# A change to a kernel

A Trainium2 kernel in raw Bass. Each change is traced through the code before it is run; then its result is given, and at the end why.

## The inputs

From the reference program:

~~~python
kernel_name = 'mk_seq_postln_d1_jaxref_r8_3d1109'
~~~

The reference program's inputs, by name, type and shape:

~~~text
L0_attn_x: float32 [4, 256, 256]
L0_attn_w_in: float32 [1280, 256]
L0_attn_w_out: float32 [256, 256]
L0_ffn_gate_w: float32 [64, 256]
L0_ffn_experts_w1: float32 [64, 176, 256]
L0_ffn_experts_w2: float32 [64, 256, 176]
L0_ffn_shared_gate_up: float32 [704, 256]
L0_ffn_shared_down: float32 [256, 352]
~~~

## The kernel

This version passes the check below. Parts that the changes do not touch are left out, as marked.

~~~python
from contextlib import ExitStack
import concourse.bass as bass
from concourse import mybir
P = 128
F32 = mybir.dt.float32
BF16 = mybir.dt.bfloat16
U32 = mybir.dt.uint32
I32 = mybir.dt.int32
ALU = mybir.AluOpType
ACT = mybir.ActivationFunctionType
AX_X = mybir.AxisListType.X
B, S, D = 4, 256, 256
T = B * S
TT = T // P
TB = S // P
DC = D // P
HEADS, HD, CHUNK = 16, 16, 64
E, I, K = 64, 176, 6
IH = I // 2
SI = 2 * I
SM = [128, 128, 96]
UNITS = [(n, b * S, (b + 1) * S) for b in range(B) for n in range(3)]
RMS_EPS, LN_EPS = 1.1920928955078125e-07, 1e-5
W = DC * S
LANE = 2 * HEADS
PMIN, PMAX = 1e-6, 1e6
XC, XV, XI, XS, XW = D, D + E, D + E + 8, D + E + 14, D + E + 16
TOP = 2 * E * P
MISS = 8192.0
CHOSEN = 1024.0
BIG = 3.0e38
U = 8
UP = U // 2
WP = 12
GROUPS = [1, 1] + [2] * 13 + [1] * 4
IA, IB = P, I - P
ODD = 64
HP = 2 * P + P
G = 4
ONE, ALL = 16, 16 * TT
NEAR = [1, 2, 4, 6]
NEAR_END = 10
FIELD = 4
EARLY = 2
C_ID, C_TRI, C_ONE = 0, 128, 256
C_BASE = 384
C_OWN = C_BASE + E
C_IDS = C_OWN + E
C_HS = C_IDS + TT * 8
C_HX = C_HS + DC * LANE
C_TWO, C_EPS, C_RMS = C_HX + 2 * P, C_HX + 2 * P + 1, C_HX + 2 * P + 2
C_NEAR = C_HX + 2 * P + 4
C_FIELD = C_NEAR + 4
C_END = C_FIELD + 4
KQ, KK, KV, KA, KG = 0, 1, 2, 3, 4
BK, BV, BA, BG = 1, 2, 3, 4
QIN = (0, 6, 7, 4)
QOUT = (0, 0, 6, 4)
def build(nc, x_tok, x_t, w_in, w_out, gate, w1, w2, gu, down, const, out):
    rows_dram = nc.dram_tensor("slot_rows", [E * P, XW], F32).ap()
    part_dram = nc.dram_tensor("part_rows", [T * K, D], F32).ap()
    with ExitStack() as ctx:
        def sb(name, shape, dt=F32):
            return ctx.enter_context(nc.sbuf_tensor(name, shape, dt))
        def sem(name):
            return ctx.enter_context(nc.semaphore(name))
        bank = [ctx.enter_context(nc.psum_tensor(f"bank{i}", [P, 512], F32)) for i in range(8)]
        cst = sb("cst", [P, C_END])
        xtok = sb("xtok", [P, TT, D])
        drop = sb("drop", [P, P], BF16)
        xT = sb("xT", [P, B, DC, S])
        win = sb("win", [P, 5, DC, D])
        wout = sb("wout", [P, DC, D])
        gatew = sb("gatew", [P, DC, E])
        guw = sb("guw", [P, DC, 2 * SI])
        downw = sb("downw", [P, 3, D])
        tri = sb("tri", [P, P], BF16)
        ones = sb("ones", [P, P], BF16)
        shared_mem = sb("shared_mem", [P, 18 * W])
        (av0, av1, kk0, kk1, vv0, vv1, gg0, gg1, og0, og1, pref, wk, st, yT) = [
            shared_mem[:, i * W:(i + 1) * W] for i in range(14)]
        qn = [shared_mem[:, (14 + b) * W:(15 + b) * W] for b in range(B)]
        av, kk, vv, gg, og = (av0, av1), (kk0, kk1), (vv0, vv1), (gg0, gg1), (og0, og1)
        sq = (kk1, vv1, gg1, og1)
        xgT, hT, ysb = [shared_mem[:, i * U * D:(i + 1) * U * D].rearrange("p (u d) -> p u d", u=UP if i < 2 else U)
                        for i in range(3)]
        heads = sb("heads", [P, W])
        msq = sb("msq", [P, S])
        rsq = sb("rsq", [P, S])
        res = sb("res", [P, TB, D])
        bst = sb("bst", [P, TB, 6])
        mv = sb("mv", [P, TB, 2])
        rstd = sb("rstd", [P, TB])
        x1 = sb("x1", [P, TT, XW])
        base = sb("base", [P, TT, D])
        x1T = sb("x1T", [P, DC, T])
        top = sb("top", [P, TB, 8])
        ntop = sb("ntop", [P, TB])
        left = sb("left", [P, TB, E])
        mask = sb("mask", [P, TT, E], BF16)
        ex = sb("ex", [P, TB, K])
        place_v = sb("place_v", [P, TT, E])
        gap = sb("gap", [P, TB, E])
        slot = sb("slot", [P, TT * K], U32)
        sg = [sb(f"sg{i}", [P, 512]) for i in range(2)]
        hsh = sb("hsh", [P, 3, T])
        w1s = sb("w1s", [P, WP - 4, 2 * DC * I])
        w2s = sb("w2s", [P, WP - 4, 3 * D])
        N1, N2 = 2 * DC * I, 3 * D
        inner = hsh[:].rearrange("p n t -> p (n t)")
        spare = [xT[:].rearrange("p b c s -> p (b c s)"), win[:].rearrange("p k c n -> p (k c n)"),
                 inner[:, 0:N1 + N2], inner[:, N1 + N2:2 * (N1 + N2)]]
        w1r = [w1s[:, u, :] for u in range(WP - 4)] + [m[:, 0:N1] for m in spare]
        w2r = [w2s[:, u, :] for u in range(WP - 4)] + [m[:, N1:N1 + N2] for m in spare]
        TD = TT * D
        parts = [xtok[:].rearrange("p t d -> p (t d)"), xT[:].rearrange("p b c s -> p (b c s)"),
                 win[:].rearrange("p k c n -> p (k c n)")[:, 0:TD], hsh[:].rearrange("p n t -> p (n t)")[:, 0:TD],
                 shared_mem[:, 3 * U * D:3 * U * D + TD]]
        parts.append(parts[0])
        xg = sb("xg", [P, U, XW])
        same = sb("same", [P, G, 8])
        found = sb("found", [P, G])
        den = sb("den", [P, TB])
        two = sb("two", [P, 1])
        wts = sb("wts", [P, E])
        rid = sb("rid", [P, E], U32)
        fmv = sb("fmv", [P, TT, 2])
        fstd = sb("fstd", [P, TT])
        fshift = sb("fshift", [P, TT])
        cnt = sb("cnt", [P, E])
        meta = sb("meta", [1, 1], I32)
        ends = sb("ends", [P, 16])
        end = sb("end", [16, 1])
        far_c = sb("far_c", [16, 1])
        far_n = sb("far_n", [16, 1], I32)
        near_c = sb("near_c", [16, len(NEAR)])
        near_s = sb("near_s", [16, 1])
        near_n = sb("near_n", [16, 1], I32)
        over_w = sb("over_w", [P, TT, E])
        over_z = sb("over_z", [P, TT * K], U32)
        over_f = sb("over_f", [P, TT, K])
        ident = cst[:, C_ID:C_ID + P]
        x_loaded = [sem(f"x_loaded{b}") for b in range(B)]
        k_loaded = [sem(f"k_loaded{i}") for i in range(5)]
        loaded = [sem(f"loaded{i}") for i in range(8)]
        LX, LWOUT, LGATE, LGU, LDN, LCST, LDN2, LX0 = range(8)
        warm = sem("warm")
        zero_ready = sem("zero_ready")
        rows_zeroed = sem("rows_zeroed")
        tri_ready = sem("tri_ready")
        q_ready = sem("q_ready")
        q_squared = sem("q_squared")
        q_copied = sem("q_copied")
        sumsq_ready = sem("sumsq_ready")
        msq_ready = sem("msq_ready")
        rsq_ready = sem("rsq_ready")
        qscale_ready = sem("qscale_ready")
        qn_ready = sem("qn_ready")
        a_made = sem("a_made")
        k_made = sem("k_made")
        v_made = sem("v_made")
        g_made = sem("g_made")
        a_kept = sem("a_kept")
        k_kept = sem("k_kept")
        v_kept = sem("v_kept")
        g_kept = sem("g_kept")
        kv_ready = sem("kv_ready")
        gated_q_ready = sem("gated_q_ready")
        gated_v_ready = sem("gated_v_ready")
        y_ready = sem("y_ready")
        attn_ready = sem("attn_ready")
# ... lines 172 to 183 left out
        slot_ready = sem("slot_ready")
        scattered = [sem(f"scattered{k}") for k in range(6)]
        sh_gu_ready = sem("sh_gu_ready")
        sh_silu_ready = sem("sh_silu_ready")
        sh_h_ready = sem("sh_h_ready")
        sh_y_ready = sem("sh_y_ready")
        sh_y_used = sem("sh_y_used")
        cnt_ready = sem("cnt_ready")
        meta_ready = sem("meta_ready")
# ... lines 193 to 197 left out
        landed = sem("landed")
        w_ready = [sem(f"w_ready{u}") for u in range(WP)]
        xg_ready = [sem(f"xg_ready{u}") for u in range(UP)]
        put = [sem(f"put{u}") for u in range(U)]
        found_ready = sem("found_ready")
        xt_ready = sem("xt_ready")
        xt_copied = sem("xt_copied")
        h_ready = sem("h_ready")
        silu_ready = sem("silu_ready")
        ymm_ready = sem("ymm_ready")
        y_copied = sem("y_copied")
        routed_done = sem("routed_done")
        over_zero = sem("over_zero")
# ... lines 211 to 229 left out
        def _(sp):
# ... lines 231 to 246 left out
            def load_weights(j):
                sp.dma_start(w1r[j % WP], w1[j * P:(j + 1) * P, :]).then_inc(w_ready[j % WP], 16)
                sp.dma_start(w2r[j % WP], w2[j * P:(j + 1) * P, :]).then_inc(w_ready[j % WP], 16)
            def load_rows(j):
                u = 2 * j % U
                sp.dma_start(xg[:, u:u + 2, :], rows_dram[2 * j * P:2 * (j + 1) * P, :].rearrange("(n p) w -> p n w", p=P)
                             ).then_inc(xg_ready[j % UP], 16)
            for j in range(WP - 2):
                if j == WP - 4:
                    for made in (a_made, k_made, v_made, g_made):
                        sp.wait_ge(made, B)
                load_weights(j)
            need = {}
            def load_need(k):
                lowest = sum(1 << FIELD * g for g in range(len(NEAR)))
                word = sp.value_load(near_n[8 + k:9 + k, 0:1], min_val=lowest, max_val=lowest * (ALL // ONE))
                for g in range(len(NEAR)):
                    field = word << FIELD if g == 0 else word >> FIELD * (g - 1)
                    need[k, g] = sp.to_reg(field & (15 * ONE))
            def wait_slots(j):
                if j == 0:
# ... lines 268 to 270 left out
                    for k in range(2):
                        sp.wait_ge(scattered[k], ALL)
                if j == 2:
                    load_need(4)
                    load_need(5)
                if j in NEAR:
                    for k in range(2, min(2 * j + 2, K)):
                        sp.wait_ge(scattered[k], need[k, NEAR.index(j)])
                if j == NEAR_END:
                    for k in range(2, K):
                        sp.wait_ge(scattered[k], ALL)
            for j in range(UP):
                wait_slots(j)
                load_rows(j)
            for j in range(UP, E // 2):
                sp.wait_ge(xt_ready, j - UP + 1)
                sp.wait_ge(found_ready, (2 * (j - UP) + 1) // G + 1)
                wait_slots(j)
                load_rows(j)
                if WP - 2 <= j + 2 < E // 2:
                    if j + 2 < WP:
                        sp.wait_ge(sh_y_used, TT)
                    else:
                        sp.wait_ge(ymm_ready, j + 2 - WP + 1)
                    load_weights(j + 2)
            sp.wait_ge(meta_ready, 1)
            over = sp.value_load(meta[0:1, 0:1], min_val=0, max_val=1)
            with sp.If(over > 0):
                sp.wait_ge(ymm_ready, E // 2)
                with sp.Fori(0, E // 2) as n:
                    sp.dma_start(w1r[0], w1[bass.ds(n * P, P), :]).then_inc(over_loaded, 16)
                    sp.dma_start(w2r[0], w2[bass.ds(n * P, P), :]).then_inc(over_loaded, 16)
                    sp.wait_ge(over_ymm, 2 * TT * n + 2 * TT)
                    sp.sem_inc(sp_turn, 1)
                sp.wait_ge(routed_done, 1)
            rows = part_dram.rearrange("(k p t) d -> k p (t d)", k=K, p=P)
            sp.wait_ge(far_known, 1)
            sp.wait_ge(ymm_ready, E // 2 - WP + 4)
            for k in range(K):
                if k < EARLY:
                    sp.wait_ge(landed, sp.value_load(far_n[k:k + 1, 0:1], min_val=1, max_val=E))
                else:
                    for e in range(E - K + k - (U - 1 if k == EARLY else 0), E - K + k + 1):
                        sp.wait_ge(put[e % U], 16 * (e // U + 1))
                if k == K - 1:
                    sp.wait_ge(parts_used, 1)
                for h in range(2 if k == K - 1 else 1):
                    n = TD // 2 if k == K - 1 else TD
                    sp.dma_start(parts[k][:, h * n:(h + 1) * n], rows[k][:, h * n:(h + 1) * n]
                                 ).then_inc(parts_loaded[k + h], 16)
            for t in range(TT):
                if t < TT - 1:
                    sp.wait_ge(fin_ready, t + 1)
                else:
                    sp.wait_ge(fin_last, 1)
                sp.dma_start(out[t * P:(t + 1) * P, :], base[:, t, :]).then_inc(out_stored, 16)
            sp.wait_ge(out_stored, 16 * TT)
        @block.gpsimd
        def _(pool):
            nc.gpsimd.memset(xg[:], 0.0).then_inc(zero_ready, 1)
            last_slot = pool.to_reg(E * P - 1)
            last_row = pool.to_reg(T * K - 1)
            def gates(b):
                i = b % 2
                pool.wait_ge(k_kept, b + 1)
                pool.wait_ge(v_kept, b + 1)
                nc.gpsimd.tensor_tensor(kk[i], kk[i], vv[i], ALU.mult).then_inc(kv_ready, 1)
                pool.wait_ge(g_kept, 2 * b + 2)
                nc.gpsimd.tensor_tensor(og[i], og[i], vv[i], ALU.mult).then_inc(gated_v_ready, 1)
                pool.wait_ge(qn_ready, 1 if b == 0 else B)
                nc.gpsimd.tensor_tensor(gg[i], gg[i], qn[b], ALU.mult).then_inc(gated_q_ready, 1)
            def spread(t, k):
                n = t * K + k
                nc.gpsimd.indirect_dma_start(rows_dram, bass.IndirectOffsetOnAxis(ap=slot[:, n:n + 1], axis=0),
                                             x1[:, t, :], None, bounds_check=last_slot, oob_is_err=False
                                             ).then_inc(scattered[k], 16)
            gates(0)
            gates(1)
            pool.wait_ge(rows_zeroed, 16)
            LOW = 4
            pool.wait_ge(slot_ready, 1)
            for k in range(K):
                spread(0, k)
            for k in range(LOW):
                spread(1, k)
            pool.wait_ge(slot_ready, 2)
            for k in range(LOW):
                spread(2, k)
                spread(3, k)
            for t in (1, 2):
                for k in range(LOW, K):
                    spread(t, k)
            pool.wait_ge(slot_ready, 3)
            for k in range(LOW):
                spread(4, k)
                spread(5, k)
            spread(3, LOW)
            pool.wait_ge(slot_ready, B)
            for k in range(LOW):
                spread(6, k)
                spread(7, k)
            for t in range(4, TT):
                spread(t, LOW)
            for t in range(3, TT):
                spread(t, LOW + 1)
            def put_rows(e):
                pool.wait_ge(found_ready, e // G + 1)
                pool.wait_ge(y_copied, e + 1)
                nc.gpsimd.indirect_dma_start(part_dram, bass.IndirectOffsetOnAxis(ap=rid[:, e:e + 1], axis=0),
                                             ysb[:, e % U, :], None, bounds_check=last_row, oob_is_err=False
                                             ).then_inc(put[e % U], 16)
            for e in range(E):
                put_rows(e)
            pool.sem_inc(put_issued, 1)
            for u in range(U):
                pool.wait_ge(put[u], 16 * (E // U))
            pool.wait_ge(meta_ready, 1)
            over = pool.value_load(meta[0:1, 0:1], min_val=0, max_val=1)
            with pool.If(over > 0):
                pool.wait_ge(over_zidx, 5)
                nc.gpsimd.memset(ysb[:, 0, :], 0.0).then_inc(over_zero, 1)
                pool.wait_ge(over_zero, 1)
                for n in range(TT * K):
                    nc.gpsimd.indirect_dma_start(part_dram, bass.IndirectOffsetOnAxis(ap=over_z[:, n:n + 1], axis=0),
                                                 ysb[:, 0, :], None, bounds_check=T * K - 1, oob_is_err=False
                                                 ).then_inc(over_step, 16)
                pool.wait_ge(over_step, 16 * TT * K)
                pool.wait_ge(over_added, E * (TT + 1))
            pool.sem_inc(routed_done, 1)
        @block.scalar
        def _(act):
            for b in range(B):
                act.dma_start(xT[:, b], x_t[b].rearrange("p (c t) -> p c t", c=DC)).then_inc(x_loaded[b], 16)
            act.wait_ge(warm, 2)
            nc.scalar.activation(fstd[:, 0:1], fstd[:, 1:2], ACT.Sigmoid)
            def square_q(b):
                act.wait_ge(q_copied, b + 1)
                nc.scalar.activation(sq[b], qn[b], ACT.Square).then_inc(q_squared, 1)
            def root_q(r, n):
                act.wait_ge(loaded[LCST], 16)
                act.wait_ge(sumsq_ready, n)
                nc.scalar.activation(msq[r, :], bank[5][r, 0:S], ACT.Sqrt, bias=cst[r, C_RMS:C_RMS + 1]).then_inc(msq_ready, 1)
            def keep_a(b):
                if b >= 2:
                    act.wait_ge(y_ready, b - 1)
                act.wait_ge(a_made, b + 1)
                nc.scalar.activation(av[b % 2][:], bank[BA][:], ACT.Sigmoid, bias=two[:]).then_inc(a_kept, 1)
            def free_kvg(b):
                if b == 1:
                    act.wait_ge(sumsq_ready, B)
                if b >= 2:
                    act.wait_ge(y_ready, b - 1)
            def keep_k(b):
                free_kvg(b)
                act.wait_ge(k_made, b + 1)
                nc.scalar.activation(kk[b % 2][:], bank[BK][:], ACT.Tanh).then_inc(k_kept, 1)
            def keep_v(b):
                free_kvg(b)
                act.wait_ge(v_made, b + 1)
                nc.scalar.activation(vv[b % 2][:], bank[BV][:], ACT.Copy).then_inc(v_kept, 1)
            def keep_g(b):
                free_kvg(b)
                act.wait_ge(g_made, b + 1)
                nc.scalar.activation(gg[b % 2][:], bank[BG][:], ACT.Sigmoid).then_inc(g_kept, 1)
                nc.scalar.activation(og[b % 2][:], bank[BG][:], ACT.Sigmoid, scale=-1.0).then_inc(g_kept, 1)
            def root(b):
                act.wait_ge(var_ready, b + 1)
                if b > 0:
                    act.wait_ge(x1_ready, b)
                nc.scalar.activation(rstd[:], mv[:, :, 1], ACT.Sqrt, bias=cst[:, C_EPS:C_EPS + 1]).then_inc(rstd_ready, 1)
            def keep_x1t(b):
                act.wait_ge(x1t_ready, b + 1)
                nc.scalar.activation(x1T[:, :, b * S:(b + 1) * S],
                                     bank[6][:].rearrange("p (c t) -> p c t", c=DC), ACT.Copy).then_inc(x1t_copied, 1)
            def power(b):
                act.wait_ge(ntop_ready, b + 1)
                for i in range(TB):
                    t = b * TB + i
                    nc.scalar.activation(x1[:, t, XC:XC + E], bank[5][:, i * E:(i + 1) * E], ACT.Exp, bias=ntop[:, i:i + 1])
                    ins = nc.scalar.activation(ex[:, i, :], top[:, i, 0:K], ACT.Exp, bias=ntop[:, i:i + 1],
                                               accum_out=x1[:, t, XS:XS + 1])
                ins.then_inc(exp_ready, 1)
            def shared_gate(n):
                m = SM[n % 3]
                act.wait_ge(sh_gu_ready, 2 * n + 1)
                if n >= 2:
                    act.wait_ge(sh_h_ready, n - 1)
                w = UNITS[n][2] - UNITS[n][1]
                nc.scalar.activation(sg[n % 2][0:m, 0:w], bank[1 + n % 2][0:m, 0:w], ACT.Silu).then_inc(sh_silu_ready, 1)
            keep_a(0)
            keep_k(0)
# ... lines 462 to 479 left out
            keep_k(2)
            root(1)
            keep_x1t(1)
            keep_v(3)
            power(1)
            keep_k(3)
            keep_a(3)
            keep_g(3)
            root(2)
            shared_gate(0)
            keep_x1t(2)
            shared_gate(1)
            shared_gate(2)
            power(2)
            shared_gate(3)
            shared_gate(4)
            root(3)
            shared_gate(5)
            shared_gate(6)
            keep_x1t(3)
            shared_gate(7)
            power(3)
            shared_gate(8)
            shared_gate(9)
            shared_gate(10)
            shared_gate(11)
            def silu(j):
                act.wait_ge(h_ready, j + 1)
                if j >= UP:
                    act.wait_ge(ymm_ready, j - UP + 1)
                nc.scalar.activation(hT[:, j % UP, 0:HP], bank[2 + j % 2][:, 0:HP], ACT.Silu).then_inc(silu_ready, 1)
            def weigh_y(e):
                act.wait_ge(found_ready, e // G + 1)
                if e >= U:
                    act.wait_ge(put[e % U], 16 * (e // U))
                    act.sem_inc(landed, 1)
                act.wait_ge(ymm_ready, e // 2 + 1)
                nc.scalar.activation(ysb[:, e % U, :], bank[4 + e % 4][:, 0:D], ACT.Copy,
                                     scale=wts[:, e:e + 1]).then_inc(y_copied, 1)
            firsts = [sum(GROUPS[:g]) for g in range(len(GROUPS) + 1)]
            for s in range(1, len(GROUPS) + 2):
                if s <= len(GROUPS):
                    for j in range(firsts[s - 1], firsts[s]):
                        silu(j)
                if s >= 2:
                    for e in range(2 * firsts[s - 2], 2 * firsts[s - 1]):
                        weigh_y(e)
            for u in range(U):
                act.wait_ge(put[u], 16 * (E // U))
                act.sem_inc(landed, 1)
            act.wait_ge(meta_ready, 1)
            over = act.value_load(meta[0:1, 0:1], min_val=0, max_val=1)
            with act.If(over > 0):
                with act.Fori(0, E // 2) as n:
                    for i in range(2):
                        for t in range(TT):
                            act.wait_ge(over_h, 2 * TT * n + i * TT + t + 1)
                            nc.scalar.activation(hT[:, 0, 0:HP], bank[2][:, 0:HP], ACT.Silu).then_inc(over_silu, 1)
            def root_f(g):
                act.wait_ge(fvar_ready, g + 1)
                nc.scalar.activation(fstd[:, g * TB:(g + 1) * TB], fmv[:, g * TB:(g + 1) * TB, 1], ACT.Sqrt,
                                     bias=cst[:, C_EPS:C_EPS + 1]).then_inc(fstd_ready, 1)
            def scale_f(t):
                act.wait_ge(scale_ready, t // TB + 1)
                nc.scalar.activation(base[:, t, :], base[:, t, :], ACT.Identity, bias=fshift[:, t:t + 1],
                                     scale=fstd[:, t:t + 1]).then_inc(fin_ready, 1)
# ... lines 546 to 552 left out
        def _(pe):
            mm, tp = nc.tensor.matmul, nc.tensor.transpose
            def project(out, kind, b):
                for c2 in range(DC):
                    for c in range(DC):
                        last = mm(out[:, c2 * S:(c2 + 1) * S], win[:, kind, c, c2 * P:(c2 + 1) * P],
                                  xT[:, b, c, :], start=(c == 0), stop=(c == DC - 1))
                return last
            def sum_squares(b):
                pe.wait_ge(q_squared, b + 1)
                for c in range(DC):
                    last = mm(bank[5][b * LANE:(b + 1) * LANE, 0:S],
                              cst[:, C_HS + c * LANE:C_HS + (c + 1) * LANE],
                              sq[b][:, c * S:(c + 1) * S], start=(c == 0), stop=(c == DC - 1))
                last.then_inc(sumsq_ready, 1)
            def spread_scale(b):
                r = slice(b * LANE, (b + 1) * LANE)
                for c in range(DC):
                    last = mm(bank[QOUT[b]][:, c * S:(c + 1) * S], cst[r, C_HX + c * P:C_HX + (c + 1) * P],
                              rsq[r, :], start=True, stop=True)
                last.then_inc(qscale_ready, 1)
            def kind(b, bk, k, kept, made):
                if b == 0:
                    pe.wait_ge(k_loaded[k], 16)
                else:
                    pe.wait_ge(kept, 2 * b if kept is g_kept else b)
                project(bank[bk], k, b).then_inc(made, 1)
            A_KIND, K_KIND = (BA, KA, a_kept, a_made), (BK, KK, k_kept, k_made)
            V_KIND, G_KIND = (BV, KV, v_kept, v_made), (BG, KG, g_kept, g_made)
            def attend(b):
                pe.wait_ge(y_ready, b + 1)
                if b == 0:
                    pe.wait_ge(loaded[LWOUT], 16)
                    pe.wait_ge(q_copied, 3)
                else:
                    pe.wait_ge(attn_used, b)
                for i in range(TB):
                    for c in range(DC):
                        last = mm(bank[7][:, i * D:(i + 1) * D], yT[:, c * S + i * P:c * S + (i + 1) * P],
                                  wout[:, c, :], start=(c == 0), stop=(c == DC - 1))
                last.then_inc(attn_ready, 1)
            def turn_x1(b):
                pe.wait_ge(x1_ready, b + 1)
                if b > 0:
                    pe.wait_ge(x1t_copied, b)
                else:
                    pe.wait_ge(qn_ready, 3)
                for i in range(TB):
                    for c in range(DC):
                        last = tp(bank[6][:, c * S + i * P:c * S + (i + 1) * P],
                                  x1[:, b * TB + i, c * P:(c + 1) * P], ident)
                last.then_inc(x1t_ready, 1)
            def logits(b):
                pe.wait_ge(x1t_copied, b + 1)
                if b == 0:
                    pe.wait_ge(loaded[LGATE], 16)
                    pe.wait_ge(msq_ready, 2)
                else:
                    pe.wait_ge(exp_ready, b)
                for i in range(TB):
                    for c in range(DC):
                        last = mm(bank[5][:, i * E:(i + 1) * E], x1T[:, c, b * S + i * P:b * S + (i + 1) * P],
                                  gatew[:, c, :], start=(c == 0), stop=(c == DC - 1))
                last.then_inc(logit_ready, 1)
            def ranks(b):
                pe.wait_ge(mask_ready, b + 1)
                if b == 0:
                    pe.wait_ge(tri_ready, 3)
                    pe.wait_ge(qn_ready, B)
                else:
                    pe.wait_ge(rank_used, b)
                for i in range(TB):
                    tile = b * TB + i
                    o = bank[0][:, i * E:(i + 1) * E]
                    mm(o, tri[:], mask[:, tile, :], start=True, stop=False)
                    for k in range(tile):
                        mm(o, ones[:], mask[:, k, :], start=False, stop=False)
                    last = mm(o, drop[:], mask[:, tile, :], start=False, stop=True)
                last.then_inc(rank_ready, 1)
            def shared_up(u, part):
# ... lines 633 to 646 left out
                for c in range(DC):
                    last = mm(bank[1 + 2 * part + u % 2][0:m, 0:t1 - t0], guw[:, c, col:col + m], x1T[:, c, t0:t1],
                              start=(c == 0), stop=(c == DC - 1))
                last.then_inc(sh_gu_ready, 1)
            def shared_both(u):
                shared_up(u, 0)
                shared_up(u, 1)
            def shared_down(t):
# ... lines 655 to 660 left out
                if t >= 2:
                    pe.wait_ge(sh_y_used, t - 1)
                for n, m in enumerate(SM):
                    last = mm(bank[6 + t % 2][:, 0:D], hsh[0:m, n, t * P:(t + 1) * P], downw[0:m, n, :],
                              start=(n == 0), stop=(n == 2))
                last.then_inc(sh_y_ready, 1)
            def queries(b):
                if b == 0:
                    pe.wait_ge(k_loaded[KQ], 16)
                pe.wait_ge(x_loaded[b], 16)
                if b == B - 1:
                    pe.wait_ge(g_kept, 2)
                project(bank[QIN[b]], KQ, b).then_inc(q_ready, 1)
# ... lines 674 to 739 left out
            pe.wait_ge(ends_ready, 1)
            tp(bank[0][0:16, 0:P], ends[:], ident).then_inc(ends_turned, 1)
            shared_both(9)
            shared_down(2)
            shared_down(3)
            shared_both(10)
            shared_both(11)
            shared_down(4)
            shared_down(5)
            shared_down(6)
            shared_down(7)
            pe.wait_ge(rank_used, B)
            for k in range(TT):
                last = mm(bank[5][:, 0:E], ones[:], mask[:, k, :], start=(k == 0), stop=(k == TT - 1))
            last.then_inc(cnt_ready, 1)
            def turn_x(j):
                if j == 0:
                    pe.wait_ge(near_known, 1)
                pe.wait_ge(xg_ready[j % UP], 16 * (j // UP + 1))
                if j >= 2:
                    pe.wait_ge(xt_copied, j - 1)
                for i in range(2):
                    for c in range(DC):
                        last = tp(bank[j % 2][:, i * D + c * P:i * D + (c + 1) * P],
                                  xg[:, (2 * j + i) % U, c * P:(c + 1) * P], ident)
                last.then_inc(xt_ready, 1)
            def up_first(j):
                pe.wait_ge(w_ready[j % WP], 32 * (j // WP + 1))
                if j >= 2:
                    pe.wait_ge(silu_ready, j - 1)
                if j == 0:
                    pe.wait_ge(meta_ready, 1)
                    pe.wait_ge(sh_h_ready, len(UNITS))
                pe.wait_ge(xt_copied, j + 1)
                for i in range(2):
                    for c in range(DC):
                        w = (i * DC + c) * I
                        mm(bank[2 + j % 2][:, i * P:(i + 1) * P], w1r[j % WP][:, w:w + IA],
                           xgT[:, j % UP, i * D + c * P:i * D + (c + 1) * P], start=(c == 0), stop=(c == DC - 1))
            def up_rest(j):
                for c in range(DC):
                    for i in range(2):
                        w = (i * DC + c) * I
                        last = mm(bank[2 + j % 2][i * ODD:i * ODD + IB, 2 * P:3 * P], w1r[j % WP][:, w + IA:w + I],
                                  xgT[:, j % UP, i * D + c * P:i * D + (c + 1) * P], start=(c == 0), stop=(c == DC - 1))
                last.then_inc(h_ready, 1)
            def down_first(j):
                pe.wait_ge(silu_ready, j + 1)
                for i in range(2):
                    mm(bank[4 + (2 * j + i) % 4][:, 0:D], hT[:, j % UP, i * P:(i + 1) * P], w2r[j % WP][:, i * D:(i + 1) * D],
                       start=True, stop=False)
            def down_rest(j):
                for i in range(2):
                    r = slice(i * ODD, i * ODD + IB)
                    last = mm(bank[4 + (2 * j + i) % 4][:, 0:D], hT[r, j % UP, 2 * P:3 * P], w2r[j % WP][r, 2 * D:3 * D],
                              start=False, stop=True)
                last.then_inc(ymm_ready, 1)
            firsts = [sum(GROUPS[:g]) for g in range(len(GROUPS) + 1)]
            pairs = [range(firsts[g], firsts[g + 1]) for g in range(len(GROUPS))]
            for s in range(len(GROUPS) + 2):
                if s < len(GROUPS) and s != 1:
                    for j in pairs[s]:
                        turn_x(j)
                if 1 <= s <= len(GROUPS):
                    for j in pairs[s - 1]:
                        up_first(j)
                if s >= 2:
                    if s == 3:
                        pe.wait_ge(sh_y_used, TT)
                    if s >= 4:
                        pe.wait_ge(y_copied, 2 * firsts[s - 1] - 4)
                    for j in pairs[s - 2]:
                        down_first(j)
                if 1 <= s <= len(GROUPS):
                    for j in pairs[s - 1]:
                        up_rest(j)
                if s >= 2:
                    for j in pairs[s - 2]:
                        down_rest(j)
                if s == 1:
                    turn_x(1)
            over = pe.value_load(meta[0:1, 0:1], min_val=0, max_val=1)
            with pe.If(over > 0):
                pe.wait_ge(y_copied, E)
                with pe.Fori(0, E // 2) as n:
                    pe.wait_ge(over_loaded, 32 * n + 32)
                    for i in range(2):
                        r = slice(i * ODD, i * ODD + IB)
                        for t in range(TT):
                            for c in range(DC):
                                mm(bank[2][:, i * P:(i + 1) * P], w1r[0][:, (i * DC + c) * I:(i * DC + c) * I + IA],
                                   x1T[:, c, t * P:(t + 1) * P], start=(c == 0), stop=(c == DC - 1))
                            for c in range(DC):
                                last = mm(bank[2][r, 2 * P:3 * P], w1r[0][:, (i * DC + c) * I + IA:(i * DC + c + 1) * I],
                                          x1T[:, c, t * P:(t + 1) * P], start=(c == 0), stop=(c == DC - 1))
                            last.then_inc(over_h, 1)
                            pe.wait_ge(over_silu, 2 * TT * n + i * TT + t + 1)
                            pe.wait_ge(over_added, 2 * (TT + 1) * n + i * (TT + 1) + t + 1)
                            mm(bank[6][:, 0:D], hT[:, 0, i * P:(i + 1) * P], w2r[0][:, i * D:(i + 1) * D],
                               start=True, stop=False)
                            last = mm(bank[6][:, 0:D], hT[r, 0, 2 * P:3 * P], w2r[0][r, 2 * D:3 * D],
                                      start=False, stop=True)
                            last.then_inc(over_ymm, 1)
        @block.vector
        def _(dve):
            v = nc.vector
            steps = [0]
            def link(ins):
                steps[0] += 1
                ins.then_inc(dstep, 1)
                dve.wait_ge(dstep, steps[0])
# ... lines 851 to 855 left out
            def copy_q(b):
                dve.wait_ge(q_ready, b + 1)
                v.tensor_copy(qn[b], bank[QIN[b]][:]).then_inc(q_copied, 1)
            def flip_q(r, n):
                dve.wait_ge(msq_ready, n)
                if n > 1:
                    dve.wait_ge(qscale_ready, 1)
                v.reciprocal(rsq[r, :], msq[r, :]).then_inc(rsq_ready, 1)
            def scale_q(b):
                dve.wait_ge(qscale_ready, 1 + (B - b) % B)
                v.tensor_tensor(qn[b], qn[b], bank[QOUT[b]][:], ALU.mult).then_inc(qn_ready, 1)
            def prefix(b):
                a = av[b % 2]
                dve.wait_ge(a_kept, b + 1)
                link(v.tensor_scalar(a[:], a[:], 0.6, 0.9995, ALU.max, ALU.min))
                link(v.tensor_tensor_scan(pref, heads[:], a[:], 0.0, ALU.max, ALU.mult))
                link(v.memset(a[:, S:S + 1], 0.0))
            def gate_k(b):
                dve.wait_ge(k_kept, b + 1)
                dve.wait_ge(v_kept, b + 1)
                v.tensor_tensor(kk[b % 2], kk[b % 2], vv[b % 2], ALU.mult).then_inc(kv_ready, 1)
            def gate_qv(b):
                dve.wait_ge(g_kept, 2 * b + 2)
                dve.wait_ge(qn_ready, B)
                v.tensor_tensor(gg[b % 2], gg[b % 2], qn[b], ALU.mult).then_inc(gated_q_ready, 1)
                v.tensor_tensor(og[b % 2], og[b % 2], vv[b % 2], ALU.mult).then_inc(gated_v_ready, 1)
            def recur(b):
                dve.wait_ge(kv_ready, b + 1)
                link(v.scalar_tensor_tensor(wk, pref, PMIN, kk[b % 2], ALU.min, ALU.mult))
                link(v.tensor_tensor_scan(st, av[b % 2][:], wk, 0.0, ALU.mult, ALU.add))
            def gate_state(b):
                dve.wait_ge(gated_q_ready, b + 1)
                dve.wait_ge(gated_v_ready, b + 1)
                link(v.scalar_tensor_tensor(wk, st, PMAX, gg[b % 2], ALU.mult, ALU.mult))
                if b > 0:
                    dve.wait_ge(attn_ready, b)
                v.tensor_tensor(yT, wk, og[b % 2], ALU.add).then_inc(y_ready, 1)
            def moments(b):
                dve.wait_ge(attn_ready, b + 1)
                if b < 2:
                    dve.wait_ge(loaded[(LX0, LX)[b]], 16)
                v.tensor_tensor(res[:], bank[7][:].rearrange("p (t d) -> p t d", t=TB),
                                xtok[:, b * TB:(b + 1) * TB, :], ALU.add).then_inc(attn_used, 1)
                dve.wait_ge(attn_used, b + 1)
                for i in range(TB):
                    link(v.bn_stats(bst[:, i, :], res[:, i, :]))
                for i in range(TB):
                    ins = v.bn_aggr(mv[:, i, :], bst[:, i, :])
                ins.then_inc(var_ready, 1)
            def norm(b):
                dve.wait_ge(rstd_ready, b + 1)
                link(v.reciprocal(rstd[:], rstd[:]))
                for i in range(TB):
                    ins = v.tensor_scalar(x1[:, b * TB + i, 0:D], res[:, i, :], mv[:, i, 0:1], rstd[:, i:i + 1],
                                          ALU.subtract, ALU.mult)
                ins.then_inc(x1_ready, 1)
                dve.wait_ge(x1_ready, b + 1)
            def choose(b):
                dve.wait_ge(logit_ready, b + 1)
                if b > 0:
                    dve.wait_ge(exp_ready, b)
                lg = bank[5][:, 0:TB * E].rearrange("p (t e) -> p t e", t=TB)
                for i in range(TB):
                    link(v.max(left[:, i, 0:8], lg[:, i, :]))
                link(v.tensor_copy(top[:, :, 0:6], left[:, :, 0:6]))
                for i in range(TB):
                    link(v.match_replace(left[:, i, :], top[:, i, :], lg[:, i, :], -BIG))
                v.tensor_scalar(mask[:, b * TB:(b + 1) * TB, :], left[:], -0.5 * BIG, None, ALU.is_lt).then_inc(mask_ready, 1)
                v.tensor_scalar(ntop[:], top[:, :, 0], -1.0, None, ALU.mult).then_inc(ntop_ready, 1)
            def share(b):
                dve.wait_ge(exp_ready, b + 1)
                link(v.reciprocal(den[:], x1[:, b * TB:(b + 1) * TB, XS]))
                for i in range(TB):
                    w = x1[:, b * TB + i, XC:XC + E]
                    link(v.tensor_scalar(w, w, den[:, i:i + 1], None, ALU.mult))
# ... lines 931 to 942 left out
            def find_ends():
                values = x1[:, :, XV:XV + 8].rearrange("p t k -> p k t")
                link(v.tensor_reduce(ends[:, 0:8], values, AX_X, ALU.min))
                link(v.tensor_scalar(ends[:, 0:8], ends[:, 0:8], -1.0, None, ALU.mult))
                v.tensor_reduce(ends[:, 8:16], values, AX_X, ALU.max).then_inc(ends_ready, 1)
            def count_ends():
                dve.wait_ge(ends_turned, 1)
                link(v.tensor_reduce(end[:], bank[0][0:16, 0:P], AX_X, ALU.max))
                link(v.scalar_tensor_tensor(near_c[:], cst[0:16, C_NEAR:C_NEAR + len(NEAR)], end[:],
                                            cst[0:16, C_FIELD:C_FIELD + len(NEAR)], ALU.is_le, ALU.mult))
                link(v.tensor_reduce(near_s[:], near_c[:], AX_X, ALU.add))
                v.tensor_scalar(near_n[:], near_s[:], float(sum(1 << FIELD * g for g in range(len(NEAR)))), None,
                                ALU.add).then_inc(near_known, 1)
                link(v.tensor_scalar(far_c[:], end[:], 1.0 / P, TOP / P + 0.505, ALU.mult, ALU.add))
                v.tensor_scalar(far_n[:], far_c[:], float(E), None, ALU.min).then_inc(far_known, 1)
            def shared_h(u):
                n, t0, t1 = UNITS[u]
                m = SM[n]
                dve.wait_ge(sh_gu_ready, 2 * u + 2)
                dve.wait_ge(sh_silu_ready, u + 1)
                v.tensor_tensor(hsh[0:m, n, t0:t1], sg[u % 2][0:m, 0:t1 - t0],
                                bank[3 + u % 2][0:m, 0:t1 - t0], ALU.mult).then_inc(sh_h_ready, 1)
            def add_shared(t):
                dve.wait_ge(sh_y_ready, t + 1)
                v.tensor_tensor(base[:, t, :], x1[:, t, 0:D], bank[6 + t % 2][:, 0:D], ALU.add).then_inc(sh_y_used, 1)
            prefix(0)
            copy_q(0)
# ... lines 970 to 1031 left out
            add_shared(1)
            add_shared(2)
            add_shared(3)
            shared_h(10)
            shared_h(11)
            add_shared(4)
            add_shared(5)
            add_shared(6)
            add_shared(7)
            dve.wait_ge(cnt_ready, 1)
            link(v.tensor_scalar(cnt[:], bank[5][:, 0:E], P + 0.5, None, ALU.is_gt))
            link(v.tensor_reduce(found[:, 0:1], cnt[:], AX_X, ALU.max))
            v.tensor_copy(meta[:], found[0:1, 0:1]).then_inc(meta_ready, 1)
            dve.wait_ge(meta_ready, 1)
            def look(g):
                u = g * G % U
                for j in range(G // 2):
                    dve.wait_ge(xg_ready[u // 2 + j], 16 * (g * G // U + 1))
                own = cst[:, C_OWN + g * G:C_OWN + (g + 1) * G]
                link(v.tensor_tensor(same[:], xg[:, u:u + G, XV:XV + 8], own[:, :, None].broadcast_to([P, G, 8]),
                                     ALU.is_equal))
                link(v.tensor_tensor(same[:], same[:], xg[:, u:u + G, XI:XI + 8], ALU.mult))
                link(v.tensor_reduce(found[:], same[:], AX_X, ALU.add))
                for j in range(G):
                    e = g * G + j
                    v.tensor_copy(wts[:, e:e + 1], xg[:, u + j, XC + e:XC + e + 1])
                v.tensor_scalar(rid[:, g * G:(g + 1) * G], found[:], MISS, None, ALU.add).then_inc(found_ready, 1)
            def keep_x(j):
                if j >= UP:
                    dve.wait_ge(h_ready, j - UP + 1)
                dve.wait_ge(xt_ready, j + 1)
                v.tensor_copy(xgT[:, j % UP, :], bank[j % 2][:, 0:2 * D]).then_inc(xt_copied, 1)
            for j in range(E // 2):
                keep_x(j)
                if 2 * j % G == 0:
                    look(2 * j // G)
            over_n = dve.value_load(meta[0:1, 0:1], min_val=0, max_val=1)
            with dve.If(over_n > 0):
                v.scalar_tensor_tensor(over_w[:], place_v[:], 0.5, mask[:], ALU.is_lt, ALU.mult).then_inc(over_zidx, 1)
                v.tensor_scalar(over_f[:], x1[:, :, XV:XV + K], 0.5, -MISS, ALU.is_lt, ALU.mult).then_inc(over_zidx, 1)
                dve.wait_ge(over_zidx, 2)
                v.tensor_tensor(over_w[:], over_w[:], x1[:, :, XC:XC + E], ALU.mult).then_inc(over_zidx, 1)
                v.tensor_tensor(over_f[:], over_f[:], x1[:, :, XI:XI + K], ALU.add).then_inc(over_zidx, 1)
                dve.wait_ge(over_zidx, 4)
                v.tensor_scalar(over_z[:].rearrange("p (t k) -> p t k", k=K), over_f[:], 2 * MISS, None,
                                ALU.add).then_inc(over_zidx, 1)
                dve.wait_ge(over_zidx, 5)
                with dve.Fori(0, E // 2) as n:
                    for i in range(2):
                        e = bass.ds(n * 2 + i, 1)
                        v.tensor_copy(found[:, 0:1], over_w[:, 0, e]).then_inc(over_added, 1)
                        for t in range(TT):
                            dve.wait_ge(over_ymm, 2 * TT * n + i * TT + t + 1)
                            v.scalar_tensor_tensor(base[:, t, :], bank[6][:, 0:D], over_w[:, t, e], base[:, t, :],
                                                   ALU.mult, ALU.add).then_inc(over_added, 1)
            flat = base[:].rearrange("p t d -> p (t d)")
            dve.wait_ge(put_issued, 1)
            for k in range(K - 1):
                dve.wait_ge(parts_loaded[k], 16)
                v.tensor_tensor(flat, flat, parts[k], ALU.add).then_inc(parts_used, 1)
                dve.wait_ge(parts_used, k + 1)
            def last_add(g):
                dve.wait_ge(parts_loaded[K - 1 + g // 2], 16)
                c = slice(g * TB * D, (g + 1) * TB * D)
                link(v.tensor_tensor(flat[:, c], flat[:, c], parts[K - 1][:, c], ALU.add))
                for i in range(TB):
                    link(v.bn_stats(bst[:, i, :], base[:, g * TB + i, :]))
                for i in range(TB):
                    ins = v.bn_aggr(fmv[:, g * TB + i, :], bst[:, i, :])
                ins.then_inc(fvar_ready, 1)
            def scale(g):
                r = fstd[:, g * TB:(g + 1) * TB]
                dve.wait_ge(fstd_ready, g + 1)
                link(v.reciprocal(r, r))
                v.scalar_tensor_tensor(fshift[:, g * TB:(g + 1) * TB], fmv[:, g * TB:(g + 1) * TB, 0], -1.0, r,
                                       ALU.mult, ALU.mult).then_inc(scale_ready, 1)
# ... lines 1108 to 1116 left out
def constants():
# ... lines 1118 to 1129 left out
    last = np.array(NEAR[1:] + [NEAR_END]) * 2
    c[:, C_NEAR:C_NEAR + len(NEAR)] = TOP - P * last + 1
    c[:, C_FIELD:C_FIELD + len(NEAR)] = [(ALL // ONE - 1) << FIELD * g for g in range(len(NEAR))]
    c[:, C_EPS] = LN_EPS
    c[:, C_RMS] = RMS_EPS
    for n in range(DC):
# ... lines 1136 to 1138 left out
        for b in range(B):
            c[b * LANE + head, C_HX + n * P + p] = 1.0
    return c
def kernel(**inputs):
    import numpy as np
# ... lines 1144 to 1149 left out
    turned = w2.transpose(0, 2, 1)
    pairs = np.zeros((E // 2, P, 3, D), np.float32)
    for i in range(2):
        pairs[:, :, i] = turned[i::2, 0:IA]
        pairs[:, i * ODD:i * ODD + IB, 2] = turned[i::2, IA:I]
    pairs = pairs.reshape(E // 2 * P, 3 * D)
    arrays = {
        "x_tok": x,
# ... lines 1158 to 1161 left out
        "w1": w1.reshape(E // 2, 2, I, DC, P).transpose(0, 4, 1, 3, 2).reshape(E // 2 * P, 2 * DC * I),
        "w2": pairs,
        "gu": np.asarray(inputs["L0_ffn_shared_gate_up"]).T,
        "down": np.asarray(inputs["L0_ffn_shared_down"]).T,
# ... lines 1166 to 1168 left out
    aps = [nc.dram_tensor(k, a.shape, F32, kind="ExternalInput").ap() for k, a in arrays.items()]
    out = nc.dram_tensor("out", [T, D], F32, kind="ExternalOutput").ap()
    build(nc, *aps, out)
    r = run_bass_kernel_spmd(nc, [arrays], core_ids=[0])
    return r.results[0]["out"].reshape(B, S, D)
~~~

## The check

Each version is built for the chip and then run in the instruction-level simulator with its race detector on. The run must end, and the outputs must be finite and agree with the reference within bounds. A version can fail by a data race, a semaphore race, a deadlock, NaN or inf, wrong values, a read of memory that it has not written, or a refusal by the build. The simulator fills memory that was never written with NaN and refuses most reads of bytes that still belong to an earlier tile. The race detector takes semaphore waits and drains, with what follows from them, as order. Queue order serves between TensorE's matmuls and transposes, except in the row-tile case below; on another engine it does not order a compute instruction's write after an earlier compute instruction's read, whatever the distance. It also counts as data races, when nothing orders them, two engines on one PSUM bank and 32-partition quadrant, reads included; two matmuls from different row tiles of one tiling mode into one bank and quadrant; and two Pool instructions in which different Q7 cores both read or both write the same 16 partitions, the cores being counted from each operand's start partition. A wait on an engine's compute instruction covers its earlier compute instructions. Most reads of SBUF or PSUM bytes last written under another tensor's name are refused, padding included.

## Change 1, to the kernel above

~~~diff
--- before.py
+++ after.py
@@ -32,7 +32,8 @@
 U = 8
 UP = U // 2
 WP = 12
-GROUPS = [1, 1] + [2] * 13 + [1] * 4
+GROUPS = [1, 1, 2] + [3] * 8 + [1] * 4
+UH = 6
 IA, IB = P, I - P
 ODD = 64
 HP = 2 * P + P
@@ -82,8 +83,9 @@
         qn = [shared_mem[:, (14 + b) * W:(15 + b) * W] for b in range(B)]
         av, kk, vv, gg, og = (av0, av1), (kk0, kk1), (vv0, vv1), (gg0, gg1), (og0, og1)
         sq = (kk1, vv1, gg1, og1)
-        xgT, hT, ysb = [shared_mem[:, i * U * D:(i + 1) * U * D].rearrange("p (u d) -> p u d", u=UP if i < 2 else U)
-                        for i in range(3)]
+        xgT = shared_mem[:, 0:UH * 2 * D].rearrange("p (u d) -> p u d", u=UH)
+        hT = shared_mem[:, UH * 2 * D:UH * (2 * D + HP)].rearrange("p (u d) -> p u d", u=UH)
+        ysb = shared_mem[:, UH * (2 * D + HP):UH * (2 * D + HP) + U * D].rearrange("p (u d) -> p u d", u=U)
         heads = sb("heads", [P, W])
         msq = sb("msq", [P, S])
         rsq = sb("rsq", [P, S])
@@ -115,7 +117,7 @@
         TD = TT * D
         parts = [xtok[:].rearrange("p t d -> p (t d)"), xT[:].rearrange("p b c s -> p (b c s)"),
                  win[:].rearrange("p k c n -> p (k c n)")[:, 0:TD], hsh[:].rearrange("p n t -> p (n t)")[:, 0:TD],
-                 shared_mem[:, 3 * U * D:3 * U * D + TD]]
+                 w2s[:].rearrange("p u n -> p (u n)")[:, 0:TD]]
         parts.append(parts[0])
         xg = sb("xg", [P, U, XW])
         same = sb("same", [P, G, 8])
@@ -140,6 +142,9 @@
         over_z = sb("over_z", [P, TT * K], U32)
         over_f = sb("over_f", [P, TT, K])
         ident = cst[:, C_ID:C_ID + P]
+        def y_bank(e):
+            j, i = e // 2, e % 2
+            return bank[5 + (j + i) % 3][:, i * D:(i + 1) * D]
         x_loaded = [sem(f"x_loaded{b}") for b in range(B)]
         k_loaded = [sem(f"k_loaded{i}") for i in range(5)]
         loaded = [sem(f"loaded{i}") for i in range(8)]
@@ -505,16 +510,16 @@
             shared_gate(11)
             def silu(j):
                 act.wait_ge(h_ready, j + 1)
-                if j >= UP:
-                    act.wait_ge(ymm_ready, j - UP + 1)
-                nc.scalar.activation(hT[:, j % UP, 0:HP], bank[2 + j % 2][:, 0:HP], ACT.Silu).then_inc(silu_ready, 1)
+                if j >= UH:
+                    act.wait_ge(ymm_ready, j - UH + 1)
+                nc.scalar.activation(hT[:, j % UH, 0:HP], bank[2 + j % 3][:, 0:HP], ACT.Silu).then_inc(silu_ready, 1)
             def weigh_y(e):
                 act.wait_ge(found_ready, e // G + 1)
                 if e >= U:
                     act.wait_ge(put[e % U], 16 * (e // U))
                     act.sem_inc(landed, 1)
                 act.wait_ge(ymm_ready, e // 2 + 1)
-                nc.scalar.activation(ysb[:, e % U, :], bank[4 + e % 4][:, 0:D], ACT.Copy,
+                nc.scalar.activation(ysb[:, e % U, :], y_bank(e), ACT.Copy,
                                      scale=wts[:, e:e + 1]).then_inc(y_copied, 1)
             firsts = [sum(GROUPS[:g]) for g in range(len(GROUPS) + 1)]
             for s in range(1, len(GROUPS) + 2):
@@ -765,8 +770,8 @@
                 last.then_inc(xt_ready, 1)
             def up_first(j):
                 pe.wait_ge(w_ready[j % WP], 32 * (j // WP + 1))
-                if j >= 2:
-                    pe.wait_ge(silu_ready, j - 1)
+                if j >= 3:
+                    pe.wait_ge(silu_ready, j - 2)
                 if j == 0:
                     pe.wait_ge(meta_ready, 1)
                     pe.wait_ge(sh_h_ready, len(UNITS))
@@ -774,40 +779,43 @@
                 for i in range(2):
                     for c in range(DC):
                         w = (i * DC + c) * I
-                        mm(bank[2 + j % 2][:, i * P:(i + 1) * P], w1r[j % WP][:, w:w + IA],
-                           xgT[:, j % UP, i * D + c * P:i * D + (c + 1) * P], start=(c == 0), stop=(c == DC - 1))
+                        mm(bank[2 + j % 3][:, i * P:(i + 1) * P], w1r[j % WP][:, w:w + IA],
+                           xgT[:, j % UH, i * D + c * P:i * D + (c + 1) * P], start=(c == 0), stop=(c == DC - 1))
             def up_rest(j):
                 for c in range(DC):
                     for i in range(2):
                         w = (i * DC + c) * I
-                        last = mm(bank[2 + j % 2][i * ODD:i * ODD + IB, 2 * P:3 * P], w1r[j % WP][:, w + IA:w + I],
-                                  xgT[:, j % UP, i * D + c * P:i * D + (c + 1) * P], start=(c == 0), stop=(c == DC - 1))
+                        last = mm(bank[2 + j % 3][i * ODD:i * ODD + IB, 2 * P:3 * P], w1r[j % WP][:, w + IA:w + I],
+                                  xgT[:, j % UH, i * D + c * P:i * D + (c + 1) * P], start=(c == 0), stop=(c == DC - 1))
                 last.then_inc(h_ready, 1)
             def down_first(j):
                 pe.wait_ge(silu_ready, j + 1)
+                if j == 0:
+                    pe.wait_ge(sh_y_used, TT)
+                if j >= 3:
+                    pe.wait_ge(y_copied, 2 * j - 4)
                 for i in range(2):
-                    mm(bank[4 + (2 * j + i) % 4][:, 0:D], hT[:, j % UP, i * P:(i + 1) * P], w2r[j % WP][:, i * D:(i + 1) * D],
+                    mm(y_bank(2 * j + i), hT[:, j % UH, i * P:(i + 1) * P], w2r[j % WP][:, i * D:(i + 1) * D],
                        start=True, stop=False)
             def down_rest(j):
                 for i in range(2):
                     r = slice(i * ODD, i * ODD + IB)
-                    last = mm(bank[4 + (2 * j + i) % 4][:, 0:D], hT[r, j % UP, 2 * P:3 * P], w2r[j % WP][r, 2 * D:3 * D],
+                    last = mm(y_bank(2 * j + i), hT[r, j % UH, 2 * P:3 * P], w2r[j % WP][r, 2 * D:3 * D],
                               start=False, stop=True)
                 last.then_inc(ymm_ready, 1)
             firsts = [sum(GROUPS[:g]) for g in range(len(GROUPS) + 1)]
             pairs = [range(firsts[g], firsts[g + 1]) for g in range(len(GROUPS))]
             for s in range(len(GROUPS) + 2):
                 if s < len(GROUPS) and s != 1:
-                    for j in pairs[s]:
+                    for j in pairs[s][:2]:
                         turn_x(j)
                 if 1 <= s <= len(GROUPS):
                     for j in pairs[s - 1]:
                         up_first(j)
+                if s < len(GROUPS) and s != 1:
+                    for j in pairs[s][2:]:
+                        turn_x(j)
                 if s >= 2:
-                    if s == 3:
-                        pe.wait_ge(sh_y_used, TT)
-                    if s >= 4:
-                        pe.wait_ge(y_copied, 2 * firsts[s - 1] - 4)
                     for j in pairs[s - 2]:
                         down_first(j)
                 if 1 <= s <= len(GROUPS):
@@ -1057,10 +1065,10 @@
                     v.tensor_copy(wts[:, e:e + 1], xg[:, u + j, XC + e:XC + e + 1])
                 v.tensor_scalar(rid[:, g * G:(g + 1) * G], found[:], MISS, None, ALU.add).then_inc(found_ready, 1)
             def keep_x(j):
-                if j >= UP:
-                    dve.wait_ge(h_ready, j - UP + 1)
+                if j >= UH:
+                    dve.wait_ge(h_ready, j - UH + 1)
                 dve.wait_ge(xt_ready, j + 1)
-                v.tensor_copy(xgT[:, j % UP, :], bank[j % 2][:, 0:2 * D]).then_inc(xt_copied, 1)
+                v.tensor_copy(xgT[:, j % UH, :], bank[j % 2][:, 0:2 * D]).then_inc(xt_copied, 1)
             for j in range(E // 2):
                 keep_x(j)
                 if 2 * j % G == 0:
~~~

### Trace

1. Diff, in order.
- `GROUPS` becomes [1,1,2]+[3]*8+[1]*4, and `UH = 6` is new.
- `xgT`, `hT` and `ysb` are re-laid in `shared_mem`.
- `parts[4]` moves from `shared_mem` to `w2s`.
- `y_bank(e)` is new: banks 5 to 7, half a bank per expert.
- `silu` uses `hT` slot j%6, bank 2+j%3 and waits `ymm_ready` j-5.
- `weigh_y` reads `y_bank(e)`.
- `up_first` and `up_rest` use banks 2 to 4, and `up_first` waits `silu_ready` j-2.
- `down_first` takes over the `sh_y_used` and `y_copied` waits. The stage-level ones go.
- `down_rest` uses `y_bank`.
- The third `turn_x` of a group moves behind `up_first`.
- `keep_x` uses slot j%6 and waits `h_ready` j-5.

2. Groups: 4+24+4 = 32 = `E // 2`. Firsts are 0,1,2,4,7,...,28,29,30,31. The counts agree.

3. Layout in elements: `xgT` 0:3072, `hT` 3072:3072+2304=5376, `ysb` 5376:7424. `shared_mem` has 18*512 = 9216. The three are disjoint and fit. The tile name stays `shared_mem`. The earlier attention readers precede `meta_ready`, and `up_first(0)` waits `meta_ready` and `sh_h_ready`, so the first `hT` write follows through `h_ready`.

4. `parts[4]` is `w2s` columns 0:2048 of 6144, slots 0, 1 and part of 2. Could the load overwrite weights still read? Their last users are j=24, 25, 26. Before k=4, SP has passed k=2, which waits on `put` for e=53..60. The put of 60 follows `y_copied` 61, which needs `ymm_ready` 31. All three pairs are done. On the overflow path SP waits `routed_done`, behind `over_added` E*(TT+1). Closed.

5. `xgT` slot reuse: `keep_x(6)` waits `h_ready` 1, and that increment sits on the last matmul reading slot 0. `hT`: `silu(6)` waits `ymm_ready` 1, the last reader of slot 0. Both close.

6. Up banks: `up_first(3)` writes bank 2 after `silu_ready` 1, so the ACT read of pair 0 is over. Bank 4 was last used by the shared product (`3 + u % 2`), covered by `sh_h_ready` 12 at j=0. The silu reads all partitions, including rows 48:64 and 112:128 of columns 256:384. Bank 4 was wholly written by `project` for `BG`, so these rows are finite. In `up_rest` the two open groups lie on partitions 0:48 and 64:112, different quadrants, so neither start clears the other. Closed.

7. Deadlock? At PE s=5, `down_first(6)` waits `y_copied` 8, which needs pair 3 weighed. ACT weighs group {2,3} after silu 4, 5, 6, whose `h_ready` came at PE s=4, and `ymm_ready` 4 came there too. For rows, `turn_x(12)` at s=5 needs SP past `load_weights(13)`, which waits `ymm_ready` 2; four are done. `turn_x(9)` waits `xt_copied` 8, and `keep_x(7)` needs `h_ready` 2, already there. No cycle appears. `wait_slots` is partly left out, but its printed waits keep their counts.

8. Y banks, by hand from `bank[5 + (j + i) % 3][:, i * D:(i + 1) * D]`:
- pair 0: e0 bank 5 low, e1 bank 6 high;
- pair 1: e2 bank 6 low, e3 bank 7 high;
- pair 2: e4 bank 7 low, e5 bank 5 high;
- pair 3: e6 bank 5 low, e7 bank 6 high.
So each bank carries columns of two neighbouring pairs. Does anything order ACT's read of e1 before PE's write of e2?

9. PE s=2 runs `down_first(0)`, `down_rest(0)`, giving `ymm_ready` 1. ACT then runs `weigh_y(0)` and `weigh_y(1)`, the latter reading bank 6 columns 256:512 on 128 partitions. PE s=3 reaches `down_first(1)`: it waits `silu_ready` 2, and `if j >= 3` skips the `y_copied` wait. `silu(1)` stands before `weigh_y(0)` on ACT, so `silu_ready` 2 says nothing about `weigh_y(1)`. The other PE waits up to there are `up_first(3)` on `silu_ready` 1, `xt_copied` up to 4, `w_ready`, `xg_ready` and `sh_y_used`. None follows from e1's copy. `turn_x` for pairs 4 and 5 at s=3 needs rows 4 and 5, whose reload depends on `xt_ready` and `found_ready`, not on `y_copied`. PE therefore writes bank 6 columns 0:256 with ACT's read of the same bank and all quadrants unordered. Disjoint columns do not help: the Trainium skill's PSUM page states that a collision is per bank and quadrant, whatever the columns.

10. Middle trip, j=10: `down_first(10)` waits `y_copied` 16, so e0..e15 are read. It writes e20 in bank 6 and e21 in bank 7. e16 belongs to pair 8, i=0, bank 5+8%3 = 7, and may still be under ACT's read while e21 is written there. Moreover `weigh_y(19)` (pair 9, i=1, bank 5+10%3 = 6) becomes ready at `ymm_ready` 10, just when `down_rest(10)` writes e20 in bank 6. The count 2*j-4 would fit a pair kept in its own bank, not this rotation. Last trip, j=31: e62 is in bank 6, and e61 (pair 30, i=1) is in bank 6 too, with the wait covering only through e57. Same hole.

11. A second fault: at PE s=4 the group {2,3} runs both `down_first` before any `down_rest`. e5 opens in bank 5 high, then e6 starts in bank 5 low with `start=True`. By the PSUM page a first matmul clears the written bits of the whole 2 KiB bank in its quadrants. `down_rest(2)` for e5 with `start=False` then overwrites, losing the first 128 of its 176 inner terms. The result is finite and wrong on every schedule. Groups of three repeat this.

12. Ranking. Both faults are certain. The unordered bank 6 pair of step 9 arises at pair 1, before the lost partial sum at pair 2, and a race detector meets it during the run, while wrong values surface only in the final comparison. The forecast is a PSUM bank race between ACT's `weigh_y` read and PE's `down_first`/`down_rest` write.

Verdict before the run: it fails with a data race (chance of passing: 3 in 100).

### Result

The version failed with a data race.

~~~text
PsumBankConflict: PSUM bank conflict (core 0): PE WRITE(bank6) and the earlier Activation READ(bank6) both use PSUM bank 6, partitions 0-31, and nothing orders them: the earlier instruction is Activation instruction #71 and engine PE is only synchronized with Activation instructions through #69.
Prior Instruction I-1047 : ACT Activation wait:S[ymm_ready]>=1 out=[dt.float32@shared_mem_set+5632:[[9216, 128], [1, 256]]] in=[dt.float32@bank6_set+256:[[512, 128], [1, 256]], 0, dt.float32@wts_set+1:[[64, 128], [1, 1]], 0] func=ActivationFunctionType.Copy  update:S[y_copied]++1
Current Instruction I-2028 :  PE Matmult wait:S[silu_ready]>=2 out=[dt.float32@bank6_set:[[512, 128], [1, 256]]] in=[dt.float32@w2s_set+768:[[6144, 128], [1, 256]], dt.float32@shared_mem_set+3456:[[9216, 128], [1, 128]]] start_tensor_calc=True stop_tensor_calc=False tile_size=(128, 128) tile_position=(0, 0) 
~~~

## Trying a fix

Step 9 found it: Activation's read of bank6 columns 256:512, released by `ymm_ready` 1, is unordered with PE's write at `silu_ready` 2. Each pair needs its own bank, which the count `2 * j - 4` fits; step 11's start and the pair's two row tiles then need care.

~~~diff
--- before.py
+++ after.py
@@ -145,5 +145,5 @@
         def y_bank(e):
             j, i = e // 2, e % 2
-            return bank[5 + (j + i) % 3][:, i * D:(i + 1) * D]
+            return bank[5 + j % 3][:, i * D:(i + 1) * D]
         x_loaded = [sem(f"x_loaded{b}") for b in range(B)]
         k_loaded = [sem(f"k_loaded{i}") for i in range(5)]
@@ -211,4 +211,5 @@
         silu_ready = sem("silu_ready")
         ymm_ready = sem("ymm_ready")
+        y_even = sem("y_even")
         y_copied = sem("y_copied")
         routed_done = sem("routed_done")
@@ -797,11 +798,12 @@
                 for i in range(2):
                     mm(y_bank(2 * j + i), hT[:, j % UH, i * P:(i + 1) * P], w2r[j % WP][:, i * D:(i + 1) * D],
-                       start=True, stop=False)
-            def down_rest(j):
-                for i in range(2):
-                    r = slice(i * ODD, i * ODD + IB)
-                    last = mm(y_bank(2 * j + i), hT[r, j % UH, 2 * P:3 * P], w2r[j % WP][r, 2 * D:3 * D],
-                              start=False, stop=True)
-                last.then_inc(ymm_ready, 1)
+                       start=(i == 0), stop=False)
+            def down_rest(j, i):
+                if i == 1:
+                    pe.wait_ge(y_even, j + 1)
+                r = slice(i * ODD, i * ODD + IB)
+                last = mm(y_bank(2 * j + i), hT[r, j % UH, 2 * P:3 * P], w2r[j % WP][r, 2 * D:3 * D],
+                          start=False, stop=True)
+                last.then_inc(ymm_ready if i == 1 else y_even, 1)
             firsts = [sum(GROUPS[:g]) for g in range(len(GROUPS) + 1)]
             pairs = [range(firsts[g], firsts[g + 1]) for g in range(len(GROUPS))]
@@ -823,6 +825,7 @@
                         up_rest(j)
                 if s >= 2:
-                    for j in pairs[s - 2]:
-                        down_rest(j)
+                    for i in range(2):
+                        for j in pairs[s - 2]:
+                            down_rest(j, i)
                 if s == 1:
                     turn_x(1)
~~~

Pair j reuses the bank of pair j-3, whose copies `2 * j - 4` counts. Only the even half clears the bank's bits; the odd half then overwrites where they are clear, and both remainders add. `y_even` orders row tile 0 before row tile 64, and the even remainders precede each wait, so no cycle arises. The remaining risks are an odd group without its own start and left-out lines; both seem small. Chance of passing: 85 in 100.

The patched version stopped with an error in the simulator.

~~~text
RuntimeError: I-1996: start=False matmul into bank5 outside an open accumulation group in that PSUM bank (none started, already stopped, or the data belongs to another group): missing start=True?
~~~

### A second try, on top of the first

The bank race of the first message no longer stops the run; the first patch fell short elsewhere. The new message refuses I-1996, a matmul with `start=False` into bank5 that has no open group of its own. Bank 5 is the bank of pair 0 under `bank[5 + j % 3]`, and the patched order puts the even remainder's `stop=True` before the odd remainder, which has `start=False`. Two starts in this order would bring back the loss of step 11. A repair has to give each expert its own start and close the even group before the odd one opens, if both remainders keep `stop=True`. The odd first product therefore moves behind the even remainder and takes the `y_even` wait, which still keeps the two row tiles apart.

~~~diff
--- before.py
+++ after.py
@@ -790,5 +790,5 @@
                                   xgT[:, j % UH, i * D + c * P:i * D + (c + 1) * P], start=(c == 0), stop=(c == DC - 1))
                 last.then_inc(h_ready, 1)
-            def down_first(j):
+            def down_first(j, i):
                 pe.wait_ge(silu_ready, j + 1)
                 if j == 0:
@@ -796,10 +796,9 @@
                 if j >= 3:
                     pe.wait_ge(y_copied, 2 * j - 4)
-                for i in range(2):
-                    mm(y_bank(2 * j + i), hT[:, j % UH, i * P:(i + 1) * P], w2r[j % WP][:, i * D:(i + 1) * D],
-                       start=(i == 0), stop=False)
-            def down_rest(j, i):
                 if i == 1:
                     pe.wait_ge(y_even, j + 1)
+                mm(y_bank(2 * j + i), hT[:, j % UH, i * P:(i + 1) * P], w2r[j % WP][:, i * D:(i + 1) * D],
+                   start=True, stop=False)
+            def down_rest(j, i):
                 r = slice(i * ODD, i * ODD + IB)
                 last = mm(y_bank(2 * j + i), hT[r, j % UH, 2 * P:3 * P], w2r[j % WP][r, 2 * D:3 * D],
@@ -820,12 +819,15 @@
                 if s >= 2:
                     for j in pairs[s - 2]:
-                        down_first(j)
+                        down_first(j, 0)
                 if 1 <= s <= len(GROUPS):
                     for j in pairs[s - 1]:
                         up_rest(j)
                 if s >= 2:
-                    for i in range(2):
-                        for j in pairs[s - 2]:
-                            down_rest(j, i)
+                    for j in pairs[s - 2]:
+                        down_rest(j, 0)
+                    for j in pairs[s - 2]:
+                        down_first(j, 1)
+                    for j in pairs[s - 2]:
+                        down_rest(j, 1)
                 if s == 1:
                     turn_x(1)
~~~

Every expert now opens with a start and ends with its stop before the other half of its bank opens, so the odd start clears bits of a finished sum only; the data stay. The `y_even` wait precedes the odd products, and all even remainders of the stage are issued before it, so no cycle arises. `ymm_ready` still follows both halves. What remains is a fault hidden behind the early stop, in the deeper slots or left-out lines. Chance of passing: 86 in 100.

The patched version passed the check.

The run bears out the patch as a whole, not `y_even` alone, and the patched version was not run on a chip. It cures the fault and gives up the odd first products ahead of `up_rest`. "A repair has to give each expert its own start" is too wide: by the PSUM page one start for the bank is enough when the groups use disjoint columns, as in the first patch, where the even remainder's `stop=True` came before the odd remainder. That the odd remainder was I-1996 is a reading: the message names no columns. On that reading the first patched run stopped at pair 0, before the write of `down_first(1)`, so only the second run shows the bank race gone.

## Why change 1 failed

The Trainium skill's PSUM page and the check agree: two engines on one bank and quadrant need an order, whatever the columns. Before the change `bank[4 + e % 4]` gave each expert a bank, and `2 * firsts[s - 1] - 4` covered its previous users.

The second rule is the simulator's: in this kernel `start=False` needs an open group in its PSUM bank.

A chip would be harmed if the accesses coincide: `PSUM_COLLISION`, status 1004, mostly wrong data.

The trace in hindsight. The forecast was right, and step 9 decided it.

Step 9 is false in "`xt_copied` up to 4", and its "pairs 4 and 5" leaves out a third turn. The group is 4, 5, 6, and `turn_x(6)`, placed after `up_first`, waits `xt_copied` 5 before `down_first(1)`. That count comes from `keep_x(4)`, which no y copy precedes, so the conclusion holds.

Step 10 is false in pairing `weigh_y(19)` with `down_rest(10)`. `ymm_ready` 10 comes one PE stage earlier, and before `down_rest(10)` PE passes `down_first(12)`, whose wait for `y_copied` 20 covers e19. The write of e20 left unordered against that read is the one in `down_first(10)`, which waits only `y_copied` 16, so the hole remains.

Step 7 leaned on the partly unprinted `wait_slots`.

The lost partial sum of e5 in step 11 was not run by itself; it follows from the PSUM page. Step 12 expects it to surface "only in the final comparison", but the message of the first try shows that the simulator tracks open groups, so it would likely stop there too. The trace also passed over a third hazard: the remainders of e5 and e6 come from different row tiles into bank 5 with no wait between them. The patched version has neither: the even group closes before the odd one opens, with `y_even` between them.

To carry over. When PSUM outputs are packed two to a bank, list which neighbouring outputs share each bank, then check that the writer's wait covers the other engine's read of the bank mate as well as the old user of the same columns. Check also that no second `start=True` falls inside an open group of the same bank and quadrant, that each `start=False` matmul falls inside an open group of its bank where this simulator checks its accumulation group, and that matmuls from different row tiles of one tiling mode into one bank and quadrant are ordered by a wait or an explicit drain.
